# A change to a kernel

A Trainium2 kernel in Tile. Each change is traced through the code before it is run; then its result is given, and at the end why.

## The inputs

From the reference program:

~~~python
kernel_name = 'mk_recurrent_d2_jaxref_r8_1112e0'
~~~

The reference program's inputs, by name, type and shape:

~~~text
L0_attn_x: float32 [16, 256, 128]
L0_attn_W_qkv: float32 [384, 128]
L0_attn_W_out: float32 [128, 128]
L0_attn_b_out: float32 [128]
L0_ffn_gate_w: float32 [128, 8]
L0_ffn_w1: float32 [8, 128, 64]
L0_ffn_b1: float32 [8, 64]
L0_ffn_w2: float32 [8, 64, 128]
L0_ffn_b2: float32 [8, 128]
L1_attn_theta_K: float32 [128, 128]
L1_attn_theta_V: float32 [128, 128]
L1_attn_theta_Q: float32 [128, 128]
L1_attn_W0: float32 [128, 128]
L1_attn_b0: float32 [128]
L1_ffn_Wg: float32 [128, 8]
L1_ffn_W1: float32 [8, 128, 512]
L1_ffn_b1: float32 [8, 512]
L1_ffn_W2: float32 [8, 512, 128]
L1_ffn_b2: float32 [8, 128]
~~~

## The kernel

This version passes the check below. Lines that stand in the diff are not repeated here, as marked.

~~~python
from contextlib import ExitStack
import numpy as np
import concourse.bass as bass
import concourse.tile as tile
from concourse import mybir
from concourse.bass import ds, ts
from concourse.masks import make_identity
from concourse._compat import with_exitstack
from concourse.ap import dram_disjoint_views
from concourse.bass import IndirectOffsetOnAxis
F32 = mybir.dt.float32
BF16 = mybir.dt.bfloat16
I32 = mybir.dt.int32
AF = mybir.ActivationFunctionType
ALU = mybir.AluOpType
AX = mybir.AxisListType
PSUM = bass.MemoryType.PSUM
P = 128
E = 8
G = 8
# ... lines 21 to 27 stand in the diff
ROW = P + 2
PADS = 6
NFILL = 43
NROW = NFILL * PADS * P
assert NROW == (E * CAP + 1) * SLOT
NPAD = NS * SLOT
NRES = NPAD + 2 * NT * P
PIN = NT * 2
WROW = 2 * 4 * P + 4 + P
BATCH = 8
OFF = 1e30
LN_EPS = 1e-5
ATT_EPS = 1e-6
TOP_EPS = 1e-9
ETA = float(np.float32(0.01) * np.float32(2.0 / 128))
def _constants():
    s = np.arange(P)[:, None]
    t = np.arange(P)[None, :]
    out = [t // BLK < s // BLK, s <= t]
    sel = np.zeros((P, 4 * P), bool)
    for e in range(E):
        sel[e, e * 64:(e + 1) * 64] = True
# ... lines 50 to 55 stand in the diff
    ctx: ExitStack,
    tc: tile.TileContext,
    x, wqkvT, woutT, bout, gate0, w1_0, b1_0, w2_0, b2_0,
    thKT, thVT, thQT, W0T, b0, gate1, w1_1, b1_1, w2_1, b2_1, consts, out,
):
    nc = tc.nc
    wp = ctx.enter_context(tc.tile_pool(name="weights", bufs=1))
    keep = ctx.enter_context(tc.tile_pool(name="keep", bufs=1))
    p2 = ctx.enter_context(tc.tile_pool(name="p2", bufs=2))
    p3 = ctx.enter_context(tc.tile_pool(name="p3", bufs=3))
    ps_h = ctx.enter_context(tc.tile_pool(name="ps_h", bufs=3, space=PSUM))
    ps_y = ctx.enter_context(tc.tile_pool(name="ps_y", bufs=2, space=PSUM))
    ps_t = ctx.enter_context(tc.tile_pool(name="ps_t", bufs=3, space=PSUM))
    hbm = ctx.enter_context(tc.tile_pool(name="hbm", bufs=1, space=bass.MemoryType.DRAM))
    xs = x.rearrange("(g i p) d -> g p i d", p=P, i=4)
    outs = out.rearrange("(g i p) d -> g p i d", p=P, i=4)
    X = []
    for g in range(G):
        xt = keep.tile([P, 4, P], F32, tag=f"x{g}", name=f"x{g}")
        nc.sync.dma_start(out=xt, in_=xs[g])
        X.append(xt)
    def load(eng, shape, src, name):
        t = wp.tile(shape, F32, tag=name, name=name)
        eng.dma_start(out=t, in_=src)
        return t
    ident = wp.tile([P, P], F32, tag="ident", name="ident")
    make_identity(nc, ident)
    eps_t = wp.tile([P, 1], F32, tag="eps_t", name="eps_t")
    nc.gpsimd.memset(eps_t, LN_EPS)
    wqkv_sb = load(nc.scalar, [P, 3 * P], wqkvT, "wqkv_sb")
    wout_sb = load(nc.scalar, [P, P], woutT, "wout_sb")
    WKVG = wp.tile([P, 2 * P + E], F32, tag="WKVG", name="WKVG")
    nc.scalar.dma_start(out=WKVG[:, 0:P], in_=wqkvT[:, P:2 * P])
    nc.scalar.dma_start(out=WKVG[:, 2 * P:], in_=gate0)
    bout_bc = load(nc.scalar, [P, P], bout.partition_broadcast(P), "bout_bc")
    consts_sb = load(nc.scalar, [P, consts.shape[1]], consts, "consts_sb")
# ... lines 92 to 103 stand in the diff
    res = hbm.tile([NRES, P], F32, name="res")
    wv = wts.rearrange("(e p) w -> e p w", p=P)
    for e in range(E):
        nc.sync.dma_start(out=wv[e, :, 0:4 * P], in_=w1_1[e])
        nc.sync.dma_start(
            out=wv[e, :, 4 * P:8 * P].rearrange("f (c d) -> f c d", c=4),
            in_=w2_1[e].rearrange("(c f) d -> f c d", f=P),
        )
        nc.sync.dma_start(out=wv[e, :, 8 * P:8 * P + 4], in_=b1_1[:, ts(e, 4)])
        nc.sync.dma_start(out=wv[e, :, 8 * P + 4:], in_=b2_1[e].partition_broadcast(P))
    pad = p3.tile([P, PADS, ROW], F32, tag="xw", name="pad", bufs=3)
    nc.gpsimd.memset(pad, 0.0)
    rows_q = rows.rearrange("(q p j) w -> q p j w", q=NFILL, p=P)
    for q in range(NFILL):
        nc.sync.dma_start(out=rows_q[q], in_=pad)
    nc.sync.dma_start(out=res[ds(NRES - P, P), :], in_=pad[:, 0, 0:P])
    spare = keep.tile([P, NS, 2], I32, tag="spare", name="spare")
    nc.gpsimd.iota(spare, pattern=[[SLOT, NS], [P, 2]], base=0, channel_multiplier=1)
    to = keep.tile([P, NT, 2], I32, tag="to", name="to")
    nc.gpsimd.iota(to, pattern=[[2, NT], [1, 2]], base=NPAD, channel_multiplier=PIN)
    earlier = consts_sb[:, 0:P]
    upto = consts_sb[:, P:2 * P]
    sel_sb = consts_sb[0:E, ds(2 * P, 4 * P)]
    at = 6 * P
    falling = consts_sb[:, ds(at, E)].unsqueeze(2)
# ... lines 129 to 138 stand in the diff
    nc.scalar.copy(wvT, wvp)
# ... lines 140 to 149 stand in the diff
        nc.scalar.copy(thT, thp)
        wrp = ps_t.tile([P, P], F32, tag="t", name=f"wrp{j}")
        nc.tensor.matmul(wrp, lhsT=thT, rhs=W0_sb, start=True, stop=True)
        if j == 0:
# ... lines 154 to 170 stand in the diff
    def stats(g, mv):
        for i in range(4):
            st = p3.tile([P, 6], F32, tag="st", name=f"st{g}_{i}")
            nc.vector.bn_stats(st, X[g][:, i, :])
            nc.vector.bn_aggr(mv[:, i, :], st)
    def centre(mv, rstd, n):
        nb = p3.tile([P, n], F32, tag=f"nb{n}", name="nb")
        nc.vector.scalar_tensor_tensor(nb, mv[:, :, 0], -1.0, rstd, ALU.mult, ALU.mult)
        return nb
    def turned(layer, g, xn):
        tp = ps_t.tile([P, 4, P], F32, tag="t", name=f"tp{layer}_{g}")
        for i in range(4):
            nc.tensor.transpose(tp[:, i, :], xn[:, i, :], ident)
        xnT = keep.tile([P, 4, P], F32, tag=f"xnT{g}", name=f"xnT{layer}_{g}")
        nc.scalar.copy(xnT, tp)
        return xnT
    def norm0(g):
        mv = p3.tile([P, 4, 2], F32, tag="mv", name=f"mv0_{g}")
        stats(g, mv)
        rstd = p3.tile([P, 4], F32, tag="rstd", name=f"rstd0_{g}")
        nc.scalar.activation(rstd, mv[:, :, 1], AF.Sqrt, bias=eps_t)
        nc.vector.reciprocal(rstd, rstd)
        nb = centre(mv, rstd, 4)
        xn = p2.tile([P, 4, P], F32, tag="xn", name=f"xn0_{g}")
        for i in range(4):
            nc.scalar.activation(
                xn[:, i, :], X[g][:, i, :], AF.Identity, bias=nb[:, i:i + 1], scale=rstd[:, i:i + 1]
            )
        return turned(0, g, xn)
    def inverse_root(v, n):
        V = nc.vector
        a, y, h = (p3.tile([P, n], F32, tag=t, name=t) for t in ("ir_a", "ir_y", "ir_h"))
        i = p3.tile([P, n], I32, tag="ir_i", name="ir_i")
        V.tensor_scalar(a, v, LN_EPS, None, ALU.add)
        V.tensor_scalar(i, a.bitcast(I32), 1, None, ALU.logical_shift_right)
        V.tensor_scalar(h, a, -0.5, None, ALU.mult)
        V.tensor_scalar(y.bitcast(I32), i, -1.0, 1597463007.0, ALU.mult, ALU.add)
        for _ in range(3):
            V.tensor_tensor(a, y, y, ALU.mult)
# ... lines 210 to 216 stand in the diff
        rstd = inverse_root(mv[:, :, 1], BATCH)
        nb = centre(mv, rstd, BATCH)
        out = []
        for h in range(2):
            g = 2 * q + h
            XW[g] = p3.tile([P, 2, 4, ROW], F32, tag="xw", name=f"xw{g}", bufs=3)
            xn = XW[g][:, 0, :, 0:P]
            for i in range(4):
                j = 4 * h + i
                nc.scalar.activation(
                    xn[:, i, :], X[g][:, i, :], AF.Identity, bias=nb[:, j:j + 1], scale=rstd[:, j:j + 1]
                )
            xnT = turned(1, g, xn)
# ... lines 230 to 245 stand in the diff
            return p2.tile(shape, F32, tag=f"{what}{n}", name=f"{what}_{name}", bufs=2 if n == BATCH else 1)
        def over(ap):
            return ap.unsqueeze(1).to_broadcast(sh)
        def reduce(out, in_, op):
            nc.vector.tensor_reduce(out, in_.rearrange("p e i -> p i e"), AX.X, op)
        V = nc.vector
        D, V1, ex = (tl(x, sh) for x in ("d_d", "d_v", "d_ex"))
        O = tl("d_o", [P, 2, E, n])
        m, r = tl("d_m", [P, n]), tl("d_r", [P, n])
        fall = falling.to_broadcast(sh)
        reduce(m, L, ALU.max)
        V.tensor_tensor(D, L, over(m), ALU.subtract)
        nc.scalar.activation(ex, D, AF.Tanh, scale=0.5)
        V.scalar_tensor_tensor(V1, D, 0.0, fall, ALU.is_equal, ALU.mult)
        reduce(r, V1, ALU.max)
        V.tensor_tensor(O[:, 0], V1, over(r), ALU.is_equal)
        V.scalar_tensor_tensor(D, O[:, 0], -3.0e38, D, ALU.mult, ALU.min)
        reduce(m, D, ALU.max)
        V.tensor_tensor(V1, D, over(m), ALU.is_equal)
        V.tensor_tensor(V1, V1, fall, ALU.mult)
        reduce(r, V1, ALU.max)
        V.tensor_tensor(O[:, 1], V1, over(r), ALU.is_equal)
        V.tensor_scalar(D, ex, -1.0, 1.0, ALU.mult, ALU.add)
        V.reciprocal(D, D)
        V.scalar_tensor_tensor(ex, ex, 1.0, D, ALU.add, ALU.mult)
        return O, ex, V1, r, reduce, tl
    def gate0(half, L, mask, u):
# ... lines 273 to 289 stand in the diff
        V = nc.vector
        O, ex, V1, r, reduce, tl = two_best(L, n, f"d{q}")
        S, OV = tl("d_s", sh), tl("d_ov", sh2)
        V.tensor_tensor(S, O[:, 0], O[:, 1], ALU.add)
        SC = tl("d_sc", sh)
        V.tensor_tensor_scan(
            SC.rearrange("p e i -> p (e i)"), not_first, S.rearrange("p e i -> p (e i)"),
            0.0, ALU.mult, ALU.add,
        )
        V.tensor_tensor(V1, SC, S, ALU.subtract)
        cp = ps_t.tile([P, E * n + E], F32, tag="t", name=f"cp{q}")
        nc.tensor.matmul(cp[:, 0:E * n], lhsT=strict, rhs=S.rearrange("p e i -> p (e i)"), start=True, stop=False)
        nc.tensor.matmul(cp[:, 0:E * n], lhsT=ones_sq, rhs=V1.rearrange("p e i -> p (e i)"), start=False, stop=True)
        last = tl("d_last", [P, E])
        V.tensor_copy(last, SC[:, :, n - 1])
        nc.tensor.matmul(cp[:, E * n:], lhsT=ones_sq, rhs=last, start=True, stop=True)
        V.tensor_tensor(
            S, cp[:, 0:E * n].rearrange("p (e i) -> p e i", e=E), free.unsqueeze(2).to_broadcast(sh), ALU.add
        )
        V.tensor_tensor(free, free, cp[:, E * n:], ALU.add)
# ... lines 310 to 317 stand in the diff
        V.scalar_tensor_tensor(r, r, TOP_EPS, at[:, 0, :], ALU.mult, ALU.add)
        V.tensor_tensor(r, r, at[:, 1, :], ALU.add)
        V.reciprocal(r, r)
        for h in range(BATCH // 4):
            V.tensor_tensor(
# ... lines 323 to 335 stand in the diff
        V.tensor_tensor(nb, free[0:1], region[0:1], ALU.subtract)
        V.tensor_scalar(nb, nb, 1.0 / SLOT, (SLOT - 1) / (2.0 * SLOT), ALU.mult, ALU.add)
        V.tensor_scalar(nb, nb, 12582912.0, None, ALU.add)
        V.tensor_scalar(nb, nb, 12582912.0, None, ALU.subtract)
        ends = keep.tile([1, E], F32, tag="d_ends", name="d_ends")
        V.tensor_tensor_scan(ends, ones_sq[0:1, 0:E], nb, 0.0, ALU.mult, ALU.add)
        sh = [1, NS, E]
        le = keep.tile(sh, F32, tag="d_le", name="d_le")
        V.tensor_tensor(
            le, ends.unsqueeze(1).to_broadcast(sh), slot_no.unsqueeze(2).to_broadcast(sh), ALU.is_le
        )
        sx = keep.tile([1, NS], F32, tag="d_sx", name="d_sx")
        V.tensor_reduce(sx, le, AX.X, ALU.add)
        expert = keep.tile([1, NS], I32, tag="expert", name="expert")
        V.tensor_scalar(expert, sx, float(E - 1), None, ALU.min)
        V.tensor_tensor(le, le, nb.unsqueeze(1).to_broadcast(sh), ALU.mult)
        st = keep.tile([1, NS], F32, tag="d_st", name="d_st")
        V.tensor_reduce(st, le, AX.X, ALU.add)
        V.scalar_tensor_tensor(st, sx, float(CAP), st, ALU.mult, ALU.subtract)
        V.tensor_tensor(st, st, slot_no, ALU.add)
        where = keep.tile([1, NS], I32, tag="where", name="where")
        V.tensor_scalar(where, st, float(E * CAP), None, ALU.min)
        return expert, where
    def attention(g, xnT, logits):
        qp = ps_h.tile([P, 4, P], F32, tag="h", name=f"qp{g}")
        nc.tensor.matmul(qp, lhsT=wqkv_sb[:, 0:P], rhs=xnT, start=True, stop=True)
# ... lines 362 to 381 stand in the diff
            sp = ps_y.tile([P, 2, P + 1], F32, tag="y", name=f"sp{g}_{b}")
# ... lines 383 to 403 stand in the diff
            nc.tensor.matmul(
                hp, lhsT=w1_0sb[:, ts(q, 2), :].rearrange("p e h -> p (e h)"), rhs=xnT, start=True, stop=False
# ... lines 406 to 453 stand in the diff
                TB[0:m, 0:j + 1, j].unsqueeze(2).to_broadcast(sh), ALU.mult,
            )
            nc.vector.tensor_tensor(TB[0:m, 0:j + 1, j + 1:], TB[0:m, 0:j + 1, j + 1:], t, ALU.add)
            yield
# ... lines 458 to 479 stand in the diff
            a = ps_t.tile([P, 4, P], F32, tag="t", name=f"sa{b}" + n)
            nc.tensor.matmul(a[:, 0, :], lhsT=K[:, 2 * b, :], rhs=K[:, 2 * b + 1, :], start=True, stop=True)
            nc.tensor.matmul(a[:, 1:3, :], lhsT=K[:, 2 * b, :], rhs=Q[:, ts(b, 2), :], start=True, stop=True)
            nc.tensor.matmul(a[:, 3, :], lhsT=K[:, 2 * b + 1, :], rhs=Q[:, 2 * b + 1, :], start=True, stop=True)
            Sb = p2.tile([P, 4, P], F32, tag=("T", "TT")[b], name=f"S{b}" + n)
            nc.vector.scalar_tensor_tensor(Sb, a, 1.0, mKQ, ALU.add, ALU.mult)
            S.append(Sb)
            yield
        mp = ps_t.tile([P, 4, P], F32, tag="t", name="mp" + n)
        for j in range(4):
            nc.tensor.matmul(mp[:, j, :], lhsT=B[:, j, :], rhs=D[:, j, :], start=True, stop=True)
        MT = p2.tile([P, 4, P], F32, tag="U", name="MT" + n)
        nc.scalar.copy(MT, mp)
        yield
        EE = []
        for c in range(2):
            def two(name, lhs, rhs):
                p = ps_t.tile([P, 2, P], F32, tag="t", name=name + n)
                for b in range(2):
# ... lines 499 to 509 stand in the diff
            nc.scalar.copy(y, yp)
            yield
            e = y
            for k in range(NB - 1):
                p = two(f"e{c}{k}p", lambda b: MT[:, 2 * b + c, :], lambda b: e[:, b, :])
                en = p2.tile([P, 2, P], F32, tag=f"e{c}", name=f"e{c}{k}" + n)
                nc.vector.tensor_tensor(en, p, y, ALU.add)
                e = en
                yield
            EE.append(e)
        op = ps_t.tile([P, 4, P], F32, tag="t", name="op" + n)
        for b in range(2):
# ... lines 522 to 528 stand in the diff
    WT, XG, XT, HT = {}, {}, {}, {}
    def fetch(s, table):
        why = "the numbers are sums of comparisons and counts, capped"
        e, at = (
            nc.values_load(
                t[0:1, s:s + 1], engines=[mybir.EngineType.SP], min_val=0, max_val=top,
                skip_runtime_bounds_check_because=why,
            )
            for t, top in zip(table, (E - 1, E * CAP))
        )
        xg = p3.tile([P, 2, ROW], F32, tag="xg", name=f"xg{s}", bufs=4)
        nc.sync.dma_start(out=xg, in_=rows_s[ds(at, 1)].rearrange("o h p w -> p (o h) w"))
        wt = p3.tile([P, WROW], F32, tag="wt", name=f"wt{s}", bufs=4)
        nc.sync.dma_start(out=wt, in_=wv[ds(e, 1)].rearrange("o p w -> (o p) w"))
        XG[s], WT[s] = xg, wt
    def turn(s):
        xg = XG.pop(s)
        go = p3.tile([P, 2, 2], F32, tag="go", name=f"go{s}", bufs=6)
        nc.vector.tensor_copy(go[:, :, 0], xg[:, :, P])
        nc.vector.tensor_tensor(go[:, :, 1].bitcast(I32), xg[:, :, P + 1].bitcast(I32), spare[:, s, :], ALU.max)
        xp = ps_t.tile([P, 2, P], F32, tag="t", name=f"xp{s}")
        for h in range(2):
            nc.tensor.transpose(xp[:, h, :], xg[:, h, 0:P], ident)
        xgT = p2.tile([P, SLOT], F32, tag="xgT", name=f"xgT{s}")
        nc.vector.tensor_copy(xgT, xp.rearrange("p h t -> p (h t)"))
        XT[s] = xgT, go
    def hidden(s):
        wt, xgT = WT[s], XT[s][0]
        hT = p2.tile([P, 4, SLOT], F32, tag="hT", name=f"hT1_{s}")
        for c2 in range(2):
            hp = ps_h.tile([P, 2, SLOT], F32, tag="h", name=f"hp1_{s}_{c2}")
            for c in range(2):
                nc.tensor.matmul(hp[:, c], lhsT=wt[:, ts(2 * c2 + c, P)], rhs=xgT, start=True, stop=True)
            for c in range(2):
                j = 8 * P + 2 * c2 + c
                nc.scalar.activation(hT[:, 2 * c2 + c], hp[:, c], AF.Gelu, bias=wt[:, j:j + 1])
        HT[s] = hT
        return hT
    def result(s):
        wt, hT, go = WT.pop(s), HT.pop(s), XT.pop(s)[1]
        yp = ps_y.tile([P, 2, P], F32, tag="y", name=f"yp1_{s}")
        for h in range(2):
            for c in range(4):
                nc.tensor.matmul(
                    yp[:, h, :], lhsT=hT[:, c, ts(h, P)], rhs=wt[:, ds(4 * P + c * P, P)],
                    start=(c == 0), stop=(c == 3),
                )
        y = p3.tile([P, 2, P], F32, tag="y", name=f"y{s}")
        nc.vector.tensor_tensor(y, yp, rep(wt[:, 8 * P + 4:], 2), ALU.add)
        for h in range(2):
            nc.vector.tensor_scalar(y[:, h, :], y[:, h, :], go[:, h, 0:1], None, ALU.mult)
        for h in range(2):
            nc.gpsimd.indirect_dma_start(
                out=parts_y[2 * s + h],
                out_offset=IndirectOffsetOnAxis(ap=go[:, h, 1:2].bitcast(I32), axis=0),
                in_=y[:, h, :], in_offset=None,
            )
    res_by = res[ds(NPAD, P * PIN), :].rearrange("(p i) d -> p i d", p=P)
    def gathered(g):
        tag = ("xw", "wt", "wt", "xw", "wt", "wt", "xw", "hT")[g]
        pool, bufs = (p2, 2) if tag == "hT" else (p3, {"xw": 3, "wt": 4}[tag])
        t = pool.tile([P, 4, 2, P], F32, tag=tag, name=f"fk{g}", bufs=bufs)
        eng = (nc.sync, nc.scalar)[g % 2]
        eng.dma_start(out=t.rearrange("p i k d -> p (i k) d"), in_=res_by[:, ts(g, 8), :])
# ... lines 593 to 621 stand in the diff
    for g in range(G):
        mixture0(g, xnT0[g], s0[g], mask, u)
        if g >= 2 and g % 2 == 0:
# ... lines 625 to 633 stand in the diff
            for one in (a, b):
                next(one)
                yield
    def steps():
# ... lines 638 to 649 stand in the diff
    done = 0
    for s in range(NS):
        for half in range(2):
            if half == 0:
                if s + 3 < NS:
                    fetch(s + 3, table)
                if s + 1 < NS:
                    last = hidden(s + 1)
            else:
# ... lines 659 to 672 stand in the diff
    from concourse.bass_utils import run_bass_kernel_spmd as run
    a = {name: np.asarray(v) for name, v in inputs.items()}
    laid = {
        "x": a["L0_attn_x"].reshape(NT * P, P),
        "wqkvT": a["L0_attn_W_qkv"].T,
        "woutT": a["L0_attn_W_out"].T,
        "bout": a["L0_attn_b_out"],
        "gate0": a["L0_ffn_gate_w"],
        "w1_0": a["L0_ffn_w1"],
        "b1_0": a["L0_ffn_b1"].reshape(4, P).T,
        "w2_0": a["L0_ffn_w2"],
        "b2_0": a["L0_ffn_b2"],
        "thKT": a["L1_attn_theta_K"].T,
        "thVT": a["L1_attn_theta_V"].T,
        "thQT": a["L1_attn_theta_Q"].T,
        "W0T": a["L1_attn_W0"].T,
        "b0": a["L1_attn_b0"],
        "gate1": a["L1_ffn_Wg"],
        "w1_1": a["L1_ffn_W1"],
        "b1_1": a["L1_ffn_b1"].reshape(E * 4, P).T,
        "w2_1": a["L1_ffn_W2"],
        "b2_1": a["L1_ffn_b2"],
        "consts": _constants(),
    }
    nc = bacc.Bacc("TRN2", target_bir_lowering=False, num_devices=1)
    arrays, args = {}, []
    for name, v in laid.items():
        v = np.ascontiguousarray(v)
        arrays[f"in_{name}_dram"] = v
        args.append(nc.dram_tensor(f"in_{name}_dram", v.shape, mybir.dt.from_np(v.dtype), kind="ExternalInput").ap())
    args.append(nc.dram_tensor("out_0_dram", (NT * P, P), F32, kind="ExternalOutput").ap())
    with tile.TileContext(nc) as tc:
        tile_kernel(tc, *args)
    r = run(nc, [arrays], core_ids=[0])
    return r.results[0]["out_0_dram"].reshape(16, 256, P)
~~~

## The check

Each version is built for the chip and then run in the instruction-level simulator with its race detector on. The run must end, and the outputs must be finite and agree with the reference within bounds. A version can fail by a data race, a semaphore race, a deadlock, NaN or inf, wrong values, a read of memory that it has not written, or a refusal by the build. The simulator fills memory that was never written with NaN and refuses most reads of bytes that still belong to an earlier tile. Tile gives a tile its slot at its first write; tiles of one tag take their slots in the order in which the code first writes them, while other ready work may be reordered; a deadlock over slots is found when the kernel is built.

## Change 1, to the kernel above

~~~diff
--- before.py
+++ after.py
@@ -21,7 +21,7 @@
 NT = 32
 BLK = 32
 NB = P // BLK
-STEPS = 15
+STEPS = 14
 SLOT = 256
 NS = (2 * NT * P + E * (SLOT - 1)) // SLOT
 CAP = NT * P // SLOT
@@ -50,6 +50,7 @@
     out.append(sel)
     for row in (E - np.arange(E), np.arange(E * BATCH) % BATCH > 0, np.arange(NS), np.arange(E) * CAP * SLOT):
         out.append(np.broadcast_to(row[None, :], (P, row.size)))
+    out.append(np.concatenate([s // E == np.arange(3), s % E == 0], axis=1))
     return np.concatenate(out, axis=1).astype(np.float32)
 @with_exitstack
 def tile_kernel(
@@ -92,12 +93,14 @@
     w1_0sb = load(nc.gpsimd, [P, E, 64], w1_0.rearrange("e d h -> d e h"), "w1_0sb")
     w2_0sb = load(nc.gpsimd, [P, 4, P], w2_0.rearrange("(q two) h d -> (two h) q d", two=2), "w2_0sb")
     b1_0sb = load(nc.gpsimd, [P, 4], b1_0, "b1_0sb")
-    b2_0sb = load(nc.gpsimd, [E, P], b2_0, "b2_0sb")
+    bias3 = wp.tile([3 * E, 2 * P], F32, tag="bias3", name="bias3")
+    for k in range(3):
+        nc.gpsimd.dma_start(out=bias3[ts(k, E), 0:P], in_=b2_0)
     thK_sb = load(nc.gpsimd, [P, P], thKT, "thK_sb")
     thQ_sb = load(nc.gpsimd, [P, P], thQT, "thQ_sb")
     thV_sb = load(nc.gpsimd, [P, P], thVT, "thV_sb")
     W0_sb = load(nc.gpsimd, [P, P], W0T, "W0_sb")
-    b0_bc = load(nc.gpsimd, [P, P], b0.partition_broadcast(P), "b0_bc")
+    nc.gpsimd.dma_start(out=bias3[:, P:], in_=b0.partition_broadcast(3 * E))
     gate1_sb = load(nc.gpsimd, [P, E], gate1, "gate1_sb")
     wts = hbm.tile([E * P, WROW], F32, name="wts")
     rows = hbm.tile([NROW, ROW], F32, name="rows")
@@ -129,10 +132,43 @@
     not_first = consts_sb[:, ds(at + E, E * BATCH)]
     slot_no = consts_sb[0:1, ds(at + E + E * BATCH, NS)]
     region = consts_sb[:, ds(at + E + E * BATCH + NS, E)]
+    third = consts_sb[0:3 * E, ds(at + 2 * E + E * BATCH + NS, 4)]
     ones_sq = wp.tile([P, P], F32, tag="ones_sq", name="ones_sq")
     nc.gpsimd.memset(ones_sq, 1.0)
+    minus_eta = wp.tile([P, 1], F32, tag="minus_eta", name="minus_eta")
+    nc.gpsimd.memset(minus_eta, -ETA)
     strict = wp.tile([P, P], F32, tag="strict", name="strict")
-    nc.vector.tensor_tensor(strict, upto, ident, ALU.subtract)
+    sel_off = wp.tile([E, 4 * P], BF16, tag="sel_off", name="sel_off")
+    mKQ = wp.tile([P, 4, P], F32, tag="mKQ", name="mKQ")
+    nc.gpsimd.memset(mKQ, -ETA)
+    free = keep.tile([P, E], F32, tag="free", name="free")
+    B2 = wp.tile([3 * E, P], BF16, tag="B2", name="B2")
+    starts = wp.tile([3 * E, P], BF16, tag="starts", name="starts")
+    B0 = wp.tile([3 * E, 2 * P + E], BF16, tag="B0", name="B0")
+    def prepare():
+        n = 3 * E
+        hi, mid = (wp.tile([n, 2 * P], BF16, tag=t, name=t) for t in ("hi", "mid"))
+        a, acc = (p2.tile([n, 2 * P], F32, tag=t, name=f"third_{t}", bufs=2) for t in ("R2", "y"))
+        V = nc.gpsimd
+        V.tensor_copy(hi, bias3)
+        V.tensor_tensor(a, bias3, hi, ALU.subtract)
+        V.tensor_copy(mid, a)
+        V.tensor_tensor(a, a, mid, ALU.subtract)
+        V.tensor_scalar(acc, hi, third[:, 0:1], None, ALU.mult)
+        V.tensor_scalar(bias3, mid, third[:, 1:2], None, ALU.mult)
+        V.tensor_tensor(acc, acc, bias3, ALU.add)
+        V.tensor_scalar(a, a, third[:, 2:3], None, ALU.mult)
+        V.tensor_tensor(B2, acc[:, 0:P], a[:, 0:P], ALU.add)
+        V.memset(B0, 0.0)
+        for k in range(2):
+            V.tensor_tensor(B0[:, ts(k, P)], acc[:, P:], a[:, P:], ALU.add)
+        V.tensor_copy(starts, third[:, 3:4].to_broadcast([n, P]))
+        V = nc.vector
+        V.tensor_tensor(strict, upto, ident, ALU.subtract)
+        V.tensor_scalar(sel_off, sel_sb, OFF, None, ALU.mult)
+        for j in (1, 3):
+            V.tensor_scalar(mKQ[:, j, :], upto, -ETA, None, ALU.mult)
+        V.tensor_copy(free, region)
     wvp = ps_t.tile([P, P], F32, tag="t", name="wvp")
     nc.tensor.transpose(wvp, wqkv_sb[:, 2 * P:], ident)
     wvT = p2.tile([P, P], F32, tag="kvs", name="wvT")
@@ -140,10 +176,8 @@
     wvo = ps_t.tile([P, P], F32, tag="t", name="wvo")
     nc.tensor.matmul(wvo, lhsT=wvT, rhs=wout_sb, start=True, stop=True)
     nc.vector.tensor_copy(WKVG[:, P:2 * P], wvo)
-    sel_off = wp.tile([E, 4 * P], BF16, tag="sel_off", name="sel_off")
-    nc.vector.tensor_scalar(sel_off, sel_sb, OFF, None, ALU.mult)
     WRO = wp.tile([P, 2 * P + E], F32, tag="WRO", name="WRO")
-    for j, th in enumerate((thK_sb, thQ_sb)):
+    def merged(j, th):
         thp = ps_t.tile([P, P], F32, tag="t", name=f"thp{j}")
         nc.tensor.transpose(thp, th, ident)
         thT = p2.tile([P, P], F32, tag="kvs", name=f"thT{j}")
@@ -154,17 +188,11 @@
             nc.vector.tensor_tensor(WRO[:, 0:P], wrp, thV_sb, ALU.subtract)
         else:
             nc.vector.tensor_copy(WRO[:, P:2 * P], wrp)
-    nc.vector.tensor_copy(WRO[:, 2 * P:], gate1_sb)
-    mKK = wp.tile([P, P], F32, tag="mKK", name="mKK")
-    nc.vector.tensor_scalar(mKK, earlier, -ETA, None, ALU.mult)
-    mKQ = wp.tile([P, 4, P], F32, tag="mKQ", name="mKQ")
-    nc.gpsimd.memset(mKQ, -ETA)
-    for j in (1, 3):
-        nc.vector.tensor_scalar(mKQ[:, j, :], upto, -ETA, None, ALU.mult)
+            nc.vector.tensor_copy(WRO[:, 2 * P:], gate1_sb)
     DT = [keep.tile([P, 4, P], F32, tag=f"DT{j}", name=f"DT{j}") for j in range(3)]
     for j in range(3):
         nc.gpsimd.memset(DT[j], 0.0)
-    blk_in = hbm.tile([P, NT, BLK], F32, name="blk_in")
+    kk_hbm = hbm.tile([P, NT, P], F32, name="kk_hbm")
     blk_out = hbm.tile([NT * NB, BLK, BLK], F32, name="blk_out")
     def rep(ap, n):
         return ap.unsqueeze(1).to_broadcast([ap.shape[0], n, ap.shape[1]])
@@ -210,7 +238,7 @@
             V.tensor_tensor(a, a, h, ALU.mult)
             V.scalar_tensor_tensor(y, a, 1.5, y, ALU.add, ALU.mult)
         return y
-    def norm1(q, logits):
+    def norm1(q):
         mv = p3.tile([P, BATCH, 2], F32, tag="mv1", name=f"mv1_{q}")
         for h in range(2):
             stats(2 * q + h, mv[:, ts(h, 4), :])
@@ -230,16 +258,15 @@
             nc.gpsimd.tensor_copy(XW[g][:, 1, :, 0:P], xn)
             for k in range(2):
                 nc.gpsimd.tensor_copy(XW[g][:, k, :, ROW - 1].bitcast(I32), to[:, ts(g, 4), k])
-            RO = keep.tile([P, 4, 2, P], F32, tag=f"RO{g}", name=f"RO{g}")
+            if h == 0:
+                RO = keep.tile([P, BATCH, 2 * P + E], F32, tag=f"RO{q}", name=f"RO{q}")
             for i in range(4):
                 rp = ps_h.tile([P, 2 * P + E], F32, tag="h", name=f"rp{g}_{i}")
-                nc.tensor.matmul(rp, lhsT=xnT[:, i, :], rhs=WRO, start=True, stop=True)
-                nc.vector.tensor_copy(logits[:, :, 4 * h + i], rp[:, 2 * P:])
-                nc.vector.tensor_tensor(
-                    RO[:, i], rp[:, 0:2 * P].rearrange("p (k d) -> p k d", k=2), rep(b0_bc, 2), ALU.add
-                )
-            out.append((xnT, RO))
-        return out
+                nc.tensor.matmul(rp, lhsT=xnT[:, i, :], rhs=WRO, start=True, stop=False)
+                nc.tensor.matmul(rp, lhsT=starts, rhs=B0, start=False, stop=True)
+                nc.scalar.copy(RO[:, 4 * h + i, :], rp)
+            out.append((xnT, RO[:, ts(h, 4), :]))
+        return out, RO[:, :, 2 * P:].rearrange("p i e -> p e i")
     def two_best(L, n, name):
         sh = [P, E, n]
         def tl(what, shape):
@@ -273,17 +300,17 @@
         n = NT // 2
         V = nc.vector
         O, ex, V1, r, reduce, tl = two_best(L, n, f"g{half}")
-        mk = mask[:, ts(half, n), :].rearrange("p i e -> p e i")
+        mk = mask[:, ts(half, n), 0:E].rearrange("p i e -> p e i")
         V.tensor_tensor(mk, O[:, 0], O[:, 1], ALU.add)
         V.tensor_tensor(V1, ex, mk, ALU.mult)
+        for k in (1, 2):
+            nc.gpsimd.tensor_copy(mask[:, ts(half, n), ts(k, E)], mask[:, ts(half, n), 0:E])
         reduce(r, ex, ALU.add)
         V.reciprocal(r, r)
         uh = u[:, ts(half, n)]
         reduce(uh, V1, ALU.add)
         V.scalar_tensor_tensor(uh, uh, 0.5, r, ALU.mult, ALU.mult)
     parts_r = dram_disjoint_views(rows, 2 * NT)
-    free = keep.tile([P, E], F32, tag="free", name="free")
-    nc.vector.tensor_copy(free, region)
     def dispatch(q, L):
         n = BATCH
         sh, sh2 = [P, E, n], [P, 2, E, n]
@@ -310,8 +337,8 @@
         V.tensor_tensor(OV, O, S.unsqueeze(1).to_broadcast(sh2), ALU.mult)
         at = tl("d_at", [P, 2, n])
         V.tensor_reduce(at, OV.rearrange("p k e i -> p k i e"), AX.X, ALU.add)
-        place = p2.tile([P, 2, n], I32, tag="d_place", name=f"place{q}")
-        V.tensor_copy(place, at)
+        places = tl("d_places", [P, 2, n])
+        V.tensor_copy(places, at)
         reduce(r, ex, ALU.add)
         V.tensor_tensor(OV, O, ex.unsqueeze(1).to_broadcast(sh2), ALU.mult)
         V.tensor_reduce(at, OV.rearrange("p k e i -> p k i e"), AX.X, ALU.add)
@@ -323,13 +350,16 @@
                 XW[2 * q + h][:, :, :, P], at[:, :, ts(h, 4)],
                 r[:, ts(h, 4)].unsqueeze(1).to_broadcast([P, 2, 4]), ALU.mult,
             )
-        for i in range(BATCH):
+        def send(i, convert):
+            place = p2.tile([P, 2], I32, tag="d_place", name=f"place{q}_{i}", bufs=4)
+            tc.keep_in_program_order(convert(place, places[:, :, i]))
             for k in range(2):
                 nc.gpsimd.indirect_dma_start(
                     out=parts_r[2 * (BATCH * q + i) + k],
-                    out_offset=IndirectOffsetOnAxis(ap=place[:, k, i:i + 1], axis=0),
+                    out_offset=IndirectOffsetOnAxis(ap=place[:, k:k + 1], axis=0),
                     in_=XW[2 * q + i // 4][:, k, i % 4, :], in_offset=None,
                 )
+        sends.extend((send, i) for i in range(BATCH))
     def slot_table():
         V = nc.vector
         nb = keep.tile([1, E], F32, tag="d_nb", name="d_nb")
@@ -362,20 +392,22 @@
         qT = p2.tile([P, 4, P], F32, tag="U", name=f"qT{g}")
         nc.vector.tensor_scalar(qT, qp, 0.0, ATT_EPS, ALU.max, ALU.add)
         k = p2.tile([P, 4, P], F32, tag="T", name=f"k{g}")
-        v = p2.tile([P, 4, P + 1], F32, tag="TT", name=f"v{g}")
-        nc.gpsimd.memset(v[:, :, P:], 1.0)
+        v = p2.tile([P, 4, 1 + P + E], F32, tag="TT", name=f"v{g}")
+        nc.gpsimd.memset(v[:, :, 0:1], 1.0)
         for i in range(4):
             kvp = ps_h.tile([P, 2 * P + E], F32, tag="h", name=f"kvp{g}_{i}")
             nc.tensor.matmul(kvp, lhsT=xnT[:, i, :], rhs=WKVG, start=True, stop=True)
             nc.vector.tensor_scalar(k[:, i, :], kvp[:, 0:P], 0.0, ATT_EPS, ALU.max, ALU.add)
-            nc.scalar.copy(v[:, i, 0:P], kvp[:, P:2 * P])
-            nc.vector.tensor_copy(logits[:, :, 4 * (g % 4) + i], kvp[:, 2 * P:])
-        s = keep.tile([P, 4, 2, P], F32, tag=f"RO{g}", name=f"s0_{g}")[:, :, 0, :]
+            nc.scalar.copy(v[:, i, 1:], kvp[:, P:])
+        nc.gpsimd.tensor_copy(logits[:, :, ts(g % 4, 4)], v[:, :, 1 + P:].rearrange("p i e -> p e i"))
+        if g % 2 == 0:
+            S0[g // 2] = keep.tile([P, BATCH, 2 * P + E], F32, tag=f"RO{g // 2}", name=f"s0_{g}")
+        s = S0[g // 2][:, ts(g % 2, 4), 0:P]
         kw = ps_t.tile([P, 2, P + 1], F32, tag="t", name=f"kw{g}")
         for b in range(2):
             for c in range(2):
                 j = 2 * b + c
-                nc.tensor.matmul(kw[:, b, :], lhsT=k[:, j, :], rhs=v[:, j, :], start=(c == 0), stop=(c == 1))
+                nc.tensor.matmul(kw[:, b, :], lhsT=k[:, j, :], rhs=v[:, j, 0:P + 1], start=(c == 0), stop=(c == 1))
         kws = p2.tile([P, 2, P + 1], F32, tag="kws", name=f"kws{g}")
         nc.scalar.copy(kws, kw)
         for b in range(2):
@@ -383,21 +415,21 @@
             for c in range(2):
                 nc.tensor.matmul(sp[:, c, :], lhsT=qT[:, 2 * b + c, :], rhs=kws[:, b, :], start=True, stop=True)
             z = p3.tile([P, 2], F32, tag="z", name=f"z{g}_{b}")
-            nc.vector.tensor_scalar(z, sp[:, :, P], ATT_EPS, None, ALU.add)
+            nc.vector.tensor_scalar(z, sp[:, :, 0], ATT_EPS, None, ALU.add)
             nc.vector.reciprocal(z, z)
             for c in range(2):
                 nc.vector.scalar_tensor_tensor(
-                    s[:, 2 * b + c, :], sp[:, c, 0:P], z[:, c:c + 1], bout_bc, ALU.mult, ALU.add
+                    s[:, 2 * b + c, :], sp[:, c, 1:], z[:, c:c + 1], bout_bc, ALU.mult, ALU.add
                 )
         return s
     def mixture0(g, xnT, s, mask, u):
-        mp = ps_t.tile([E, 4, P], F32, tag="t", name=f"mp0_{g}")
+        mp = ps_t.tile([3 * E, 4, P], F32, tag="t", name=f"mp0_{g}")
         for i in range(4):
             nc.tensor.transpose(mp[:, i, :], mask[:, 4 * g + i, :], ident)
-        mT = p2.tile([E, 4, P], F32, tag="mT", name=f"mT{g}")
+        off = p2.tile([E, 4, P], BF16, tag="off", name=f"off{g}")
+        nc.scalar.activation(off, mp[0:E], AF.Copy, bias=-1.0)
+        mT = p2.tile([3 * E, 4, P], BF16, tag="mT", name=f"mT{g}")
         nc.scalar.copy(mT, mp)
-        off = p2.tile([E, 4, P], BF16, tag="off", name=f"off{g}")
-        nc.scalar.activation(off, mp, AF.Copy, bias=-1.0)
         hT2 = [p2.tile([P, 2, 4, P], F32, tag="hT", name=f"hT0_{g}_{h}") for h in range(2)]
         for q in range(4):
             hp = ps_h.tile([P, 4, P], F32, tag="h", name=f"hp0_{g}_{q}")
@@ -406,48 +438,54 @@
             )
             nc.tensor.matmul(hp, lhsT=sel_off[:, ts(q, P)], rhs=off, start=False, stop=True)
             nc.scalar.activation(hT2[q // 2][:, q % 2], hp, AF.Gelu, bias=b1_0sb[:, q:q + 1])
+            if q % 2 and sends:
+                send, i = sends.pop(0)
+                send(i, nc.scalar.copy)
         yp = ps_y.tile([P, 4, P], F32, tag="y", name=f"yp0_{g}")
         for i in range(4):
             for q in range(4):
                 nc.tensor.matmul(yp[:, i, :], lhsT=hT2[q // 2][:, q % 2, i, :], rhs=w2_0sb[:, q, :], start=(q == 0), stop=False)
-            nc.tensor.matmul(yp[:, i, :], lhsT=mT[:, i, :], rhs=b2_0sb, start=False, stop=True)
-        t = p2.tile([P, 4, P], F32, tag="U", name=f"t0_{g}")
-        a = p2.tile([P, 4, P], F32, tag="T", name=f"a0_{g}")
+            nc.tensor.matmul(yp[:, i, :], lhsT=mT[:, i, :], rhs=B2, start=False, stop=True)
+        f = p2.tile([P, 4, P], F32, tag="U", name=f"f0_{g}")
+        t = p2.tile([P, 4, P], F32, tag="T", name=f"t0_{g}")
         for i in range(4):
-            ui = u[:, 4 * g + i:4 * g + i + 1]
-            nc.scalar.activation(t[:, i, :], yp[:, i, :], AF.Tanh, scale=ui)
-            nc.vector.scalar_tensor_tensor(a[:, i, :], yp[:, i, :], ui, s[:, i, :], ALU.mult, ALU.mult)
-        nc.vector.scalar_tensor_tensor(a, t, 1.0, a, ALU.add, ALU.mult)
-        nc.vector.tensor_tensor(X[g], X[g], a, ALU.add)
+            nc.scalar.activation(f[:, i, :], yp[:, i, :], AF.Copy, scale=u[:, 4 * g + i:4 * g + i + 1])
+        nc.scalar.activation(t, f, AF.Tanh)
+        nc.vector.scalar_tensor_tensor(f, t, 1.0, f, ALU.add, ALU.mult)
+        nc.vector.tensor_tensor(f, f, s, ALU.mult)
+        nc.vector.tensor_tensor(X[g], X[g], f, ALU.add)
     def keys(g, xnT):
         n = f"_{g}"
         pp = ps_t.tile([P, 4, P], F32, tag="t", name="projk" + n)
         nc.tensor.matmul(pp, lhsT=thK_sb, rhs=xnT, start=True, stop=True)
         K = keep.tile([P, 4, P], F32, tag=f"K{g}", name="K" + n)
         nc.scalar.copy(K, pp)
+        qp = ps_t.tile([P, 4, P], F32, tag="t", name="projq" + n)
+        nc.tensor.matmul(qp, lhsT=thQ_sb, rhs=xnT, start=True, stop=True)
+        nc.scalar.copy(xnT, qp)
         kk = ps_t.tile([P, 4, P], F32, tag="t", name="kk" + n)
         for i in range(4):
             nc.tensor.matmul(kk[:, i, :], lhsT=K[:, i, :], rhs=K[:, i, :], start=True, stop=True)
-        cb = p2.tile([P, 4, BLK], F32, tag="cb", name="cb" + n)
-        for i in range(NB):
-            q = ts(i, BLK)
-            nc.vector.tensor_scalar(cb[q], kk[q, :, q], 1.0, -ETA, ALU.add, ALU.mult)
-        nc.sync.dma_start(out=blk_in[:, ts(g, 4), :], in_=cb)
+        cb = p2.tile([P, 4, P], F32, tag="cb", name="cb" + n)
+        nc.scalar.activation(cb, kk, AF.Identity, bias=minus_eta, scale=-ETA)
+        nc.sync.dma_start(out=kk_hbm[:, ts(g, 4), :], in_=cb)
         return K
     NH = NT // 2
     def invert_blocks(half):
         m = NB * NH
-        NBK = p2.tile([P, BLK, BLK], F32, tag="hT", name=f"NBK{half}")
-        src = blk_in.rearrange("(i s) c t -> c i s t", i=NB)
+        NBK, TB = (
+            p3.tile([P, BLK, BLK], F32, tag=("wt", "xw")[half], name=f"{t}{half}", bufs=(4, 3)[half])
+            for t in ("NBK", "TB")
+        )
+        src = kk_hbm.rearrange("(i c) s t -> i s c t", i=NB)
         for i in range(NB):
-            nc.sync.dma_start(out=NBK[i * NH:(i + 1) * NH], in_=src[ts(half, NH), i])
-        TB = p2.tile([P, BLK, BLK], F32, tag="hT", name=f"TB{half}")
+            nc.sync.dma_start(out=NBK[i * NH:(i + 1) * NH], in_=src[i, ts(half, NH), :, ts(i, BLK)])
         nc.vector.memset(TB[0:m], 0.0)
         nc.vector.memset(TB[0:m].rearrange("p c r -> p (c r)")[:, ::BLK + 1], 1.0)
         for j in range(BLK - 1):
             n = BLK - 1 - j
             sh = [m, j + 1, n]
-            tmp = p2.tile([P, (BLK // 2) ** 2], F32, tag="tmp", name=f"inv{half}_{j}")
+            tmp = p2.tile([P, (BLK // 2) ** 2], F32, tag="tmp", name=f"inv{half}_{j}", bufs=1)
             t = tmp[0:m, 0:(j + 1) * n].rearrange("p (c r) -> p c r", r=n)
             nc.vector.tensor_tensor(
                 t, NBK[0:m, j, j + 1:].unsqueeze(1).to_broadcast(sh),
@@ -458,22 +496,16 @@
         nc.sync.dma_start(out=blk_out[ts(half, m)], in_=TB[0:m])
         yield
     blk_by = blk_out.rearrange("(h i c) s r -> h i s c r", h=2, i=NB)
-    def solve(g, xnT, K, RO):
+    def solve(g, Q, K, RO):
         n = f"_{g}"
+        R, O = RO[:, :, 0:P], RO[:, :, P:2 * P]
         D = DT[g % 3]
         for i in range(NB):
             q = ts(i, BLK)
             nc.sync.dma_start(out=D[q, :, q], in_=blk_by[g // 4, i, :, ts(g % 4, 4), :])
-        qp = ps_t.tile([P, 4, P], F32, tag="t", name="projq" + n)
-        nc.tensor.matmul(qp, lhsT=thQ_sb, rhs=xnT, start=True, stop=True)
-        Q = p2.tile([P, 4, P], F32, tag="fk0", name="Q" + n)
-        nc.scalar.copy(Q, qp)
-        yield
-        kk = ps_t.tile([P, 4, P], F32, tag="t", name="kk2" + n)
-        for i in range(4):
-            nc.tensor.matmul(kk[:, i, :], lhsT=K[:, i, :], rhs=K[:, i, :], start=True, stop=True)
         B = p2.tile([P, 4, P], F32, tag="xn", name="B" + n)
-        nc.vector.scalar_tensor_tensor(B, kk, 1.0, rep(mKK, 4), ALU.add, ALU.mult)
+        nc.sync.dma_start(out=B, in_=kk_hbm[:, ts(g, 4), :])
+        nc.vector.tensor_tensor(B, B, rep(earlier, 4), ALU.mult)
         yield
         S = []
         for b in range(2):
@@ -499,11 +531,11 @@
                     nc.tensor.matmul(p[:, b, :], lhsT=lhs(b), rhs=rhs(b), start=True, stop=True)
                 return p
             if c == 0:
-                r = RO[:, 0:4:2, 0, :]
+                r = R[:, 0:4:2, :]
             else:
                 rp = two("r2p", lambda b: S[b][:, 0, :], lambda b: EE[0][:, b, :])
                 r = p2.tile([P, 2, P], F32, tag="R2", name="R2" + n)
-                nc.vector.tensor_tensor(r, rp, RO[:, 1:4:2, 0, :], ALU.add)
+                nc.vector.tensor_tensor(r, rp, R[:, 1:4:2, :], ALU.add)
                 yield
             yp = two(f"y{c}p", lambda b: D[:, 2 * b + c, :], lambda b: r[:, b, :])
             y = p2.tile([P, 2, P], F32, tag="y", name=f"y{c}" + n)
@@ -522,7 +554,7 @@
             nc.tensor.matmul(op[:, 2 * b, :], lhsT=S[b][:, 1, :], rhs=EE[0][:, b, :], start=True, stop=True)
             nc.tensor.matmul(op[:, 2 * b + 1, :], lhsT=S[b][:, 2, :], rhs=EE[0][:, b, :], start=True, stop=False)
             nc.tensor.matmul(op[:, 2 * b + 1, :], lhsT=S[b][:, 3, :], rhs=EE[1][:, b, :], start=False, stop=True)
-        nc.vector.tensor_tensor(RO[:, :, 1, :], op, RO[:, :, 1, :], ALU.add)
+        nc.vector.tensor_tensor(O, op, O, ALU.add)
         yield
     parts_y = dram_disjoint_views(res, 2 * NS)
     rows_s = rows.rearrange("(b h p) w -> b h p w", h=2, p=P)
@@ -593,29 +625,32 @@
         return t
     def last_add(g, s, both):
         f = p2.tile([P, 4, P], F32, tag=("U", "xn")[g % 2], name=f"f{g}")
-        eng = (nc.vector, nc.gpsimd)[g % 2]
-        eng.tensor_tensor(f, both[:, :, 0, :], both[:, :, 1, :], ALU.add)
+        nc.vector.tensor_tensor(f, both[:, :, 0, :], both[:, :, 1, :], ALU.add)
         nc.scalar.activation(f, f, AF.Silu)
         nc.vector.tensor_tensor(f, f, s, ALU.mult)
         nc.vector.tensor_tensor(X[g], X[g], f, ALU.add)
     def some(work, n):
         for _ in range(n):
             next(work, None)
-    mask = keep.tile([P, NT, E], F32, tag="mask", name="mask")
+    mask = keep.tile([P, NT, 3 * E], F32, tag="mask", name="mask")
     u = keep.tile([P, NT], F32, tag="u", name="u")
-    xnT0, s0 = [], []
+    xnT0, s0, S0, sends = [], [], {}, []
     for g in range(G):
         if g % 4 == 0:
             logits0 = p2.tile([P, E, NT // 2], F32, tag="logits0", name=f"logits0_{g}")
         xnT0.append(norm0(g))
         s0.append(attention(g, xnT0[g], logits0))
+        if g == 1:
+            prepare()
         if g % 4 == 3:
             gate0(g // 4, logits0, mask, u)
+    for j, th in enumerate((thK_sb, thQ_sb)):
+        merged(j, th)
     XW, first, K1, blocks = {}, [], [], []
     def second(q):
-        logits1 = p2.tile([P, E, BATCH], F32, tag="logits1", name=f"logits1_{q}")
-        first.extend(norm1(q, logits1))
-        dispatch(q, logits1)
+        pair, logits = norm1(q)
+        first.extend(pair)
+        dispatch(q, logits)
         K1.extend(keys(g, first[g][0]) for g in (2 * q, 2 * q + 1))
         if q % 2:
             blocks.append(invert_blocks(q // 2))
@@ -625,9 +660,11 @@
             second(g // 2 - 1)
         if blocks:
             some(blocks[0], 10)
+    some(blocks[0], BLK)
+    while sends:
+        send, i = sends.pop(0)
+        send(i, nc.scalar.copy)
     second(G // 2 - 1)
-    some(blocks[0], BLK)
-    table = slot_table()
     def both(g):
         a, b = (solve(j, first[j][0], K1[j], first[j][1]) for j in (g, g + 1))
         for _ in range(STEPS):
@@ -638,12 +675,14 @@
         for g in range(0, G, 2):
             yield from both(g)
     work = steps()
+    for n in range(2 * STEPS):
+        some(work, 1)
+        if sends:
+            send, i = sends.pop(0)
+            send(i, nc.vector.tensor_copy)
+    table = slot_table()
     for s in range(3):
         fetch(s, table)
-    for _ in range(STEPS):
-        some(work, 2)
-        some(blocks[1], 2)
-    some(blocks[1], BLK)
     turn(0)
     hidden(0)
     turn(1)
@@ -659,14 +698,16 @@
                 if s + 2 < NS:
                     turn(s + 2)
                 result(s)
-            due = min(6 * STEPS, (2 * s + half + 1) * 6 * STEPS // (2 * NS - 6))
+            some(blocks[1], 2)
+            due = (2 * s + half + 1) * 6 * STEPS // (2 * NS + 2)
             some(work, due - done)
             done = due
+    some(work, 6 * STEPS - done)
     warm = p3.tile([P, 1], F32, tag="warm", name="warm", bufs=1)
     nc.scalar.activation(warm, last[:, 3, 0:1], AF.Silu)
     sums = [gathered(g) for g in range(G)]
     for g in range(G):
-        last_add(g, first[g][1][:, :, 1, :], sums[g])
+        last_add(g, first[g][1][:, :, P:2 * P], sums[g])
         (nc.sync, nc.scalar)[g % 2].dma_start(out=outs[g], in_=X[g])
 def kernel(**inputs):
     import concourse.bacc as bacc
~~~

### Trace

1. Hunks in order.
- `STEPS` 15 to 14.
- `consts` gains 4 columns (`third`).
- `bias3` [24,256] replaces `b2_0sb` and `b0_bc`.
- `prepare()` writes `B2`, `B0`, `starts` (bf16), `strict`, `sel_off`, `mKQ[:,1/3]`, `free`, with p2 tags "R2", "y".
- `merged(j, th)` defers the `WRO` writes; `mKK` goes; `kk_hbm` replaces `blk_in`.
- `norm1`: `RO{q}` [P,8,264], second matmul into `rp`, logits become a view of `RO`.
- `gate0`: `mask` 24 wide.
- `dispatch`: scatters deferred to `sends`; `place` [P,2], bufs 4.
- `attention`: `v` is [ones | V | logits], `S0` on tag `RO{g//2}`.
- `mixture0`: `mp` 24 partitions, bf16 `mT`, drains `sends`.
- `keys`: Q overwrites `xnT`; `cb` full width.
- `invert_blocks`: `NBK`, `TB` on "wt" (4) or "xw" (3); `tmp` bufs 1.
- `solve`: B loaded from `kk_hbm`.
- Driver: `blocks[1]` runs inside the slot loop; new `due`.

2. Does `STEPS` match the yields of `solve`? B 1, S 2, MT 1; c=0: y 1 plus NB-1=3; c=1: r 1, y 1, 3; final 1. Total 1+2+1+4+5+1=14. The old 15 included the removed Q yield. `both` yields 28 times per pair, 112 in all.

3. Work count. The pre-loop takes 28 steps, exactly `both(0)`. NS=(8192+2040)//256=39, so `due=(2s+half+1)*84//80`; the last value is 78*84//80=81, and `some(work, 84-81)` completes 112.

4. Does `solve(4)` read `blk_out` half 1 before it is written? `invert_blocks` has 31 yields, then the DMA and one more yield, so the 32nd `next` traces the write. At 2 per half-step that is t=16 (t=2s+half+1), if the line stands at the level of `due`. `both(4)` starts when `due`≥29: t*84//80≥29 gives t=28. If the line sat inside the `else`, 2 per s, the 32nd comes at s=15, t=32, too late. In the diff it has the indentation of `due`, so it runs each half. The write at t=16 precedes the read at t=28.

5. Bias split. `third` columns 0..2 select rows 0-7, 8-15, 16-23; column 3 is s%8==0. The offset `at+2E+E*BATCH+NS` follows `region`. `B2` rows hold hi, mid, lo, and `mT` holds the mask three times, so `mT.T@B2` = mask·b2 with about 24 bits. `starts` has ones in rows 0, 8, 16, so `starts.T@B0` = hi+mid+lo of b0; columns 256:264 are zero from the memset. All operands are SBUF and start at partition 0, legal on GpSimd. The Trainium skill, "GPSIMD Engine Reference", warns that consecutive Pool instructions are unordered across cores; here every instruction keeps the same partitions 0-23 in and out, so no core reads another's rows.

6. PSUM groups. `rp` is 264 fp32, 1056 bytes, one bank: start=True then start=False over identical columns and all 128 partitions, so it accumulates. fp32 and bf16 operands are in separate matmuls, each with matching dtypes. `yp[:, i]` closes its group before the next start. `mp` [24,4,128] is 2 KiB, four fp32 transposes without accumulation. `off` and `mT` both read it on ScalarE.

7. Writers before first reads. `prepare()` is traced at g==1; `sel_off`, `B2` are first read in `mixture0`, `starts`, `B0`, `strict`, `free` in `second`, `mKQ` in `solve`. `merged` precedes `norm1`. `mask[...,8:24]` is copied after `mk` is written. `kk_hbm[:, ts(g,4)]` is written for g=0..3 before `blocks[0]` is first advanced (after `second(1)`), and g=4..7 before `blocks[1]`. `v` columns 0 and 1:137 are written; `kw` takes 0:129, so column 0 is the normaliser, as `z` now reads.

8. Block indexing. `src[i, s, c, t]` = `kk_hbm[32i+c, s, t]`; `NBK[16i+tile, c, t]` is the diagonal block row c, column t, as the old `blk_in` view gave. `cb` = -ETA·kk - ETA = (kk+1)(-ETA), and `B` = `cb`·`earlier` equals the old product with `mKK`.

9. Tag `RO{q}`, one slot. `RO{q}` is first written in `second(q)`, traced after `mixture0(2q+2)`, for q=3 after `mixture0(7)`; the readers of `S0[q]` are `mixture0(2q)` and `(2q+1)`, both earlier. `nc.scalar.copy(xnT, qp)` follows every read of `xnT` by `rp`, `pp`, `qp`.

10. Tag "xw", 3 slots, with deferred sends. Each `mixture0` pops 2 sends (q=1,3). `second(0)` after g=2 takes XW0, XW1 and queues 8. g=3, g=4 pop 4: i=0..3, which free XW0. `second(1)` writes XW2 into the third slot (`pad` is long released) and XW3 into XW0's. Slots: XW1, XW2, XW3. g=5, g=6 pop i=4..7 of q=0, freeing XW1. `second(2)` after g=6: XW4 takes XW1's slot. XW5 needs XW2's slot, whose four sends are still in the list, untraced.

11. Can those sends run before XW5's first write? XW5's first write is `nc.scalar.activation(xn...)`. The sends for XW2 are traced in `mixture0(7)` (2) and the `while sends` loop. Each needs `convert(place, places[:, :, i])` on ScalarE, reading `places` of q=1, tag "d_places8" with 2 slots, so `places` of q=2 takes q=0's freed slot. Tile may reorder ready work, so data alone does not bind them: they depend on `dispatch(1)` only, and "d_place" order is among sends. The binding is `tc.keep_in_program_order(convert(...))`.

12. What that call pins. By its name the ScalarE copy stays at its traced place on ScalarE's in-order queue, behind the activation that writes XW5 in `second(2)`. Then XW5's write waits for a slot, the slot waits for XW2's scatters, those wait for the copy, and the copy stands behind XW5's write. Its exact reach is not printed and the Trainium skill does not say; if it only orders pinned instructions among themselves, the cycle does not close.

13. Step 10 rests on `second(g // 2 - 1)` under `g >= 2 and g % 2 == 0`, both printed, so the count holds: 8 sends queued but only 4 popped per `second`. At `second(2)` the live tiles XW2, XW3, XW4, XW5 number four against three slots. The explicit drain before `second(3)` clears that later point only.

14. Remaining places. At `second(3)` all earlier XW are drained; XW6, XW7 go out in the first 8 of 28 steps, before `NBK1`, `TB1` take "xw". `NBK0`, `TB0` finish before `fetch` needs "wt". `slot_table` and `fetch` follow every scatter into `rows`. SBUF: `RO` moves from 32 KiB to 33 KiB, `cb` +3 KiB, "fk0" frees 4 KiB; growth is small.

15. Weighing. Values, indices and first writes close. The one open fault is the "xw" overcommit at `second(2)`. It becomes a cycle only if the pinned copies cannot pass XW5's stalled write. A stalled slot request does not place its instruction in the queue, and other ready work may be scheduled meanwhile; the copies of q=1 have their inputs ready, and earlier pinned copies are done. The printed lines therefore show a cycle only under the strict reading of the pin. The riskiest access is XW5's first write, released by the `send` scatters of `XW[2]`; a pass is forecast narrowly, with a build-time deadlock the alternative.

Verdict before the run: it passes the check (chance of passing: 57 in 100).

### Result

The version was refused by the build.

~~~text
ValueError: Not enough space for pool "p3" with 38.78125 kb per partition, max_allocated=0 in MemoryType.SB. There was 38.4375 kb per partition left
  Pool allocated at kernel.py:66
  line 746, in kernel: tile_kernel(tc, *args)
~~~

## Trying a fix

The message is about SBUF space: `p3` wants 38.78125 KiB per partition and 38.4375 are left, so 352 bytes are missing. The printed tags of `p3` give the demand exactly with 32-byte padding: "xw" 12480, "wt" 18560, "xg" 4224, "y" 3072 and small tiles 1376, in all 39712 bytes. The change leaves those sizes alone; it fills the pools opened earlier, `wp`, `keep` and `p2` taken together. Its largest addition there is `cb`, which grows from [P, 4, BLK] to [P, 4, P], from 512 to 2048 bytes, in the two default slots of `p2`: 3072 bytes more. Step 14 counted this growth but not the room. A repair has to free 352 bytes. `cb` is short-lived, written by one activation and read by one DMA, so one slot suffices and frees 2048 bytes.

~~~diff
--- before.py
+++ after.py
@@ -467,5 +467,5 @@
         for i in range(4):
             nc.tensor.matmul(kk[:, i, :], lhsT=K[:, i, :], rhs=K[:, i, :], start=True, stop=True)
-        cb = p2.tile([P, 4, P], F32, tag="cb", name="cb" + n)
+        cb = p2.tile([P, 4, P], F32, tag="cb", name="cb" + n, bufs=1)
         nc.scalar.activation(cb, kk, AF.Identity, bias=minus_eta, scale=-ETA)
         nc.sync.dma_start(out=kk_hbm[:, ts(g, 4), :], in_=cb)
~~~

One slot fewer for `cb` frees 2048 bytes against the 352 missing, leaving 1696. The next `cb` waits only for the previous DMA into `kk_hbm`, which needs nothing from a later tile, so this slot adds no cycle. The space refusal came before slots were scheduled, so it may hide the open point of steps 10 to 12: XW5 waits for scatters of XW2 that are traced later behind pinned copies. That remains the main risk. Chance of passing: 66 in 100.

The patched version deadlocked.

~~~text
DeadlockException: Deadlock detected!
Tile B_2_2801 (needed by I-2802, InstDMACopy from kernel.py::507) is waiting for a slot of tag 'xn' of pool 'p2' (bufs=2); all of that tag's slots are held by B_0_2467, B_1_2482.
Tile xw5_1949 (needed by I-1962, InstTensorCopy from kernel.py::260) is waiting for a slot of tag 'xw' of pool 'p3' (bufs=3); all of that tag's slots are held by xw2_1516, xw3_1548, xw4_1917.
If the tiles on a line above must be live at the same time, raise bufs= for their tag or give some of them another tag.
  line 745, in kernel: with tile.TileContext(nc) as tc:
~~~

### A second try, on top of the first

The first try cured the space refusal; a deadlock it hid now shows, the one steps 10 to 13 suspected. xw5 waits for a slot of "xw"; its three are held by xw2, xw3 and xw4. `if q % 2 and sends:` pops two sends in each `mixture0`, four between two calls of `second`, though `dispatch` queues eight. At `second(2)` all eight sends of q=1 are untraced. xw2's slot needs the first four, whose ScalarE copies are kept in program order and here stand behind the activations that write xw5. That closes the cycle. B_2 is likely only a follower: the solves are traced later and need tiles queued behind the stalled ones. The repair has to trace eight sends between calls: one after each of the four hidden chunks. Three slots and the pinning stay.

~~~diff
--- before.py
+++ after.py
@@ -439,5 +439,5 @@
             nc.tensor.matmul(hp, lhsT=sel_off[:, ts(q, P)], rhs=off, start=False, stop=True)
             nc.scalar.activation(hT2[q // 2][:, q % 2], hp, AF.Gelu, bias=b1_0sb[:, q:q + 1])
-            if q % 2 and sends:
+            if sends:
                 send, i = sends.pop(0)
                 send(i, nc.scalar.copy)
~~~

`mixture0(3)` and `(4)` now trace all eight sends of q=0, `(5)` and `(6)` all eight of q=1, so each `second` finds the earlier "xw" tiles with every reader traced. `mixture0(7)` takes four of q=2 and the `while` drains the rest. Four `d_place` slots turn over through scatters already traced. Left as risks are another cycle around the sends pinned on VectorE in the first steps, or a value or race fault not yet reached. Chance of passing: 77 in 100.

The patched version passed the check.

The runs confirm that at least the 352 missing bytes were recovered and, with four sends traced per `mixture0`, no slot cycle is left; it was not run on a chip. The patches cure both refusals. `cb` gives up the overlap of two copies, while the pinning and three "xw" slots stay. The sends fall closer together. `hi` and `mid`, used once in `prepare`, still hold 1024 bytes of `wp`. That B_2 only followed remains an inference.

## Why change 1 failed

The SBUF pools must fit together; the rule comes from the first message, and the Trainium skill, "SBUF — State Buffer", gives about 208 KiB usable. `p3` did not grow; it is the last SBUF pool opened. The pools before it, in bytes rounded up to 32 per tile:
- `wp`: `hi` and `mid` +1024, `B2` and `starts` +512, `B0` +544, `minus_eta` and `consts` +64, `mKK` -512; net +1632.
- `keep`: `mask` +2048, `RO` +1024.
- `p2`: "cb" +3072, "TT" +256, "d_places8" +128, "fk0" -4096, "mT" -2048, "tmp" -1024, "logits1" -512; net -4224.

The total is +480, so the earlier kernel likely had only 128 bytes spare, if no left-out line uses these tags.

The second rule comes from the deadlock message: a slot must be released by work that can be scheduled before its next tile is written. Before the change each `dispatch` traced its own scatters, so every reader of an "xw" tile preceded the next call of `second`.

On a chip. The build refuses this version, so no program exists and nothing reaches a chip.

The trace in hindsight. Step 14 fell short at "growth is small". Its three numbers are right, but it omits `mask` at `3 * E` (+2 KiB), the new `wp` tiles and several savings. The net growth was indeed small; the step assumed headroom and never formed a total. The printed tiles give about 92.6 KiB for `keep`, 21.7 for `wp` and 55.1 for `p2`, which beside `p3` called for a sum in bytes.

Step 15 was false in calling the "xw" overcommit "the one open fault", since the shortage of SBUF was open too. It also weighed the overcommit the wrong way: the version with only the space mended deadlocked at xw5, which bears out the reading in which the pinned copies cannot pass. The message names the slots and not the copies, so the part of the pin is inferred from the code.

Step 11 named `nc.scalar.activation(xn...)` as XW5's first write. That holds for the order of the code, but not for the schedule: the instruction that asks for the slot is a tensor copy at line 260, which by the diff's numbering is the GpSimd copy from `to`. The cycle stands, since the activation writes the same tile.

To carry over. When a change adds or widens tiles, add up every SBUF pool (largest tile per tag times `bufs`) against the usable 208 KiB or so. A net growth of a few hundred bytes can be refused, and the pool that the message names need not be the one that grew. When a change defers the readers of a tile and pins them in program order, count that all of them are traced before the write that needs its slot.
